# A change to a kernel

A Trainium2 kernel in raw Bass. Each change is traced through the code before it is run; then its result is given, and at the end why.

## The inputs

The reference program's inputs, by name, type and shape:

~~~text
x: float32 [6250, 256]
src: int32 [106250]
dst: int32 [106250]
edge_type_3: int32 [106250]
node_type_4: int32 [6250]
L0_gnn_W_Q: float32 [3, 4, 8, 32, 32]
L0_gnn_W_K: float32 [3, 4, 8, 32, 32]
L0_gnn_W_V: float32 [3, 4, 8, 32, 32]
L0_gnn_W_E: float32 [3, 3, 8, 32, 32]
L0_gnn_mu: float32 [3, 8, 3]
L0_gnn_Wo: float32 [3, 256, 256]
L0_gnn_bo: float32 [3, 256]
L0_gnn_ln1_g: float32 [3, 256]
L0_gnn_ln1_b: float32 [3, 256]
L0_gnn_ln2_g: float32 [3, 256]
L0_gnn_ln2_b: float32 [3, 256]
L0_gnn_w1: float32 [3, 256, 1024]
L0_gnn_b1: float32 [3, 1024]
L0_gnn_w2: float32 [3, 1024, 256]
L0_gnn_b2: float32 [3, 256]
L0_gnn_out_g: float32 [256]
L0_gnn_out_b: float32 [256]
L0_ffn_W_gat: float32 [256, 16]
L0_ffn_att_src: float32 [4, 4]
L0_ffn_att_dst: float32 [4, 4]
L0_ffn_b_gat: float32 [16]
L0_ffn_ln_gamma: float32 [16]
L0_ffn_ln_beta: float32 [16]
L0_ffn_W1: float32 [4, 256, 512]
L0_ffn_b1: float32 [4, 512]
L0_ffn_W2: float32 [4, 512, 256]
L0_ffn_b2: float32 [4, 256]
L0_ffn_edge_index: int32 [2, 131072]
~~~

## The kernel

This version passes the check below. Parts that the changes do not touch are left out, as marked.

~~~python
from contextlib import ExitStack
import concourse.bass as bass
from concourse import mybir
F32 = mybir.dt.float32
I32 = mybir.dt.int32
U32 = mybir.dt.uint32
BF16 = mybir.dt.bfloat16
ALU = mybir.AluOpType
ACT = mybir.ActivationFunctionType
AX = mybir.AxisListType
ds = bass.ds
P = 128
D = 256
HEADS, HD = 8, 32
# ... lines 15 to 18 left out
BUCKETS = 49
LAST = N - (BUCKETS - 1) * P
G = 8
GH, EXPERTS, GW = 4, 4, 16
MF = 512
DFF = 1024
AW = HEADS * (HD + 1)
KV = D + AW
NEG = -1.0e30
# ... lines 28 to 34 left out
    e.edges, e.per, e.tiles, e.group, e.groups = edges, per_partition, tiles, group, tiles // group
    e.steps, e.chunks = tiles // (2 * G), -(-tiles // P)
    return e
GNN = edge_shape(106250, 832, 4)
# ... lines 39 to 69 left out
    def at(self, sem, step, event=None, back=0):
        per = self.per_step[sem.name]
        return step * per + ((self.depth - back) * per + (per if event is None else event + 1))
# ... lines 73 to 82 left out
    k.ident = k.sb("ident", [P, P])
# ... lines 84 to 119 left out
def sort_edges(nc, k, name, e, src_in, dst_in, type_in, T):
    nc_, L, steps = nc, e.per, e.per // (2 * G)
    with Phase(nc, name) as f:
        pos = f.sb("pos", [P, L])
        pos_i = f.sb("pos_i", [P, L], I32)
        load = f.sb("load", [P, L, 4])
# ... lines 126 to 132 left out
        with ExitStack() as tmp:
# ... lines 134 to 142 left out
            tile_no, owner = sb("tile_no", [P, e.chunks]), sb("owner", [P, e.chunks])
# ... lines 144 to 149 left out
            with nc.Block() as block:
# ... lines 151 to 155 left out
                def _(sp):
# ... lines 157 to 166 left out
                    with nc.allow_non_contiguous_dma(reason="a few words"):
                        sp.dma_start(T.owner.rearrange("a (c p) -> (a p) c", p=P), owner_i[:]).then_inc(mapped, 16)
                    sp.wait_ge(mapped, 32)
                @block.tensor
                def _(pe):
                    pe.wait_ge(counted, 1)
                    nc.tensor.matmul(sums[:, 0:BUCKETS], k.tri[:], cnt[:], start=True, stop=True)
                    nc.tensor.matmul(sums[:, 64:64 + BUCKETS], k.ones[:], cnt[:], start=True, stop=True).then_inc(counted, 1)
                @block.vector
                def _(dve):
# ... lines 177 to 186 left out
                    V.memset(owner[:], 0.0).then_inc(filled, 1)
# ... lines 188 to 241 left out
                    V.tensor_copy(owner_i[:], owner[:]).then_inc(ranked, 1)
# ... lines 243 to 255 left out
        with nc.Block() as block:
            @block.vector
            def _(dve):
                V = nc.vector
                for g in range(2):
                    V.tensor_copy(stage_pos[g][:], pos_i[:, g * G:(g + 1) * G])
                    V.tensor_copy(stage_rec[g][:], load[:, g * G:(g + 1) * G, :]).then_inc(staged[g], 1)
                with dve.Fori(1, steps, 1) as i:
                    for g in range(2):
# ... lines 265 to 267 left out
                        V.tensor_copy(stage_rec[g][:], load[:, ds(i * 2 * G + g * G, G), :]).then_inc(staged[g], 1)
            @block.gpsimd
            def _(pool):
                with pool.Fori(0, steps, 1) as i:
                    for g in range(2):
                        pool.wait_ge(staged[g], i + 1 + CREDIT)
                        pool.sem_inc(issued, 1)
# ... lines 275 to 279 left out
                for g in range(2):
                    pool.wait_ge(written[g], 16 * G * steps)
def spread_edges(nc, k, name, e, T, gnn):
    with Phase(nc, name) as f:
        rec = f.pair("rec", [P, P, 4])
        rows = f.pair("rows", [P, P], BF16)
        last, reset = f.pair("last", [P, P]), f.pair("reset", [P, P])
# ... lines 287 to 291 left out
        with nc.Block() as block:
# ... lines 293 to 303 left out
            def _(dve):
# ... lines 305 to 308 left out
                for c, n in chunks:
                    g = c % 2
                    dve.wait_ge(loaded[g], 16 * (c // 2 + 1))
                    if c >= 2:
                        dve.wait_ge(stored[g], (16 * (HEADS + 1) if gnn else 16) * (c // 2))
# ... lines 314 to 344 left out
            def _(act):
# ... lines 346 to 352 left out
                for g in range(2):
                    act.wait_ge(stored[g], (16 * (HEADS + 1) if gnn else 16) * ((e.chunks + 1 - g) // 2))
class Step:
    def __init__(self, i, g, unroll, total):
        self.i, self.g, self.unroll, self.total = i, g, unroll, total
    def n(self, d=0):
        return self.i * self.unroll + (self.g + d)
    def slot(self, d=0):
        return (self.g + d) % self.unroll
    def turn(self, d=0):
        return self.i + (self.g + d) // self.unroll
    def real(self, d=0):
        return not isinstance(self.i, int) or 0 <= self.n(d) < self.total
def steps(eng, total, unroll, lead, lag, body):
    for g in range(-lead, unroll):
        body(Step(0, g, unroll, total))
    with eng.Fori(1, total // unroll - 1, 1) as i:
        for g in range(unroll):
            body(Step(i, g, unroll, total))
    for g in range(unroll + lag):
        body(Step(total // unroll - 1, g, unroll, total))
class Norm:
    def __init__(self, nc, k, f, name):
        self.nc, self.k = nc, k
        self.stats, self.mv, self.rstd = f.pair(name + "_stats", [P, 6]), f.pair(name + "_mv", [P, 2]), f.pair(name + "_rstd", [P, 1])
        self.measured, self.rooted = f.sem(name + "_measured"), f.sem(name + "_rooted")
    def moments(self, dve, g, x, eps=1e-5):
# ... lines 380 to 384 left out
        nc.vector.tensor_single_scalar(self.mv[g][:, 1:2], self.mv[g][:, 1:2], eps, op=ALU.add).then_inc(self.measured, 1)
    def root(self, pool, g, s):
        pool.wait_ge(self.measured, s + 1 + CREDIT)
        self.nc.gpsimd.tensor_tensor(self.rstd[g][:], self.mv[g][:, 1:2], self.k.power[:], ALU.pow).then_inc(self.rooted, 1)
# ... lines 389 to 391 left out
class PairNorm:
    def __init__(self, nc, k, f, name):
        self.nc, self.k, self.f = nc, k, f
        self.stats, self.mv, self.rstd = f.pair(name + "_stats", [P, 2, 6]), f.pair(name + "_mv", [P, 2, 2]), f.pair(name + "_rstd", [P, 2])
        self.measured, self.rooted = f.sem(name + "_measured"), f.sem(name + "_rooted")
    def moments(self, dve, r, x, eps=1e-5):
        V = self.nc.vector
# ... lines 399 to 404 left out
        V.tensor_single_scalar(self.mv[r][:, :, 1], self.mv[r][:, :, 1], eps, op=ALU.add).then_inc(self.measured, 1)
    def root(self, pool, r, n):
        pool.wait_ge(self.measured, self.f.at(self.measured, n))
        self.nc.gpsimd.tensor_tensor(self.rstd[r][:], self.mv[r][:, :, 1], self.k.power[:].to_broadcast([P, 2]), ALU.pow).then_inc(self.rooted, 1)
# ... lines 409 to 414 left out
def first_norm(nc, k):
    with Phase(nc, "first") as f:
# ... lines 417 to 420 left out
        with nc.Block() as block:
# ... lines 422 to 443 left out
            def _(act):
                with act.Fori(0, NODE_TILES // 2, 1) as i:
                    for g in range(2):
                        act.wait_ge(done, i * 2 + g + 1 + CREDIT)
                        act.dma_start(rows_of(k.X, i * 2 + g), y[g][:]).then_inc(stored[g], 16)
                for g in range(2):
                    act.wait_ge(stored[g], 16 * (NODE_TILES // 2) + 16)
def project(nc, k, l):
    QKV = 3 * HD
    with Phase(nc, "project") as f:
# ... lines 454 to 469 left out
        with nc.Block() as block:
            @block.sync
            def _(sp):
# ... lines 473 to 481 left out
                sp.dma_start(mu[:].rearrange("p h t -> p (h t)"),
                             k.mu[ds(l, 1), :, :].rearrange("a h t -> a (h t)").to_broadcast([P, HEADS * EDGE_TYPES])).then_inc(weights, 16)
                def body(st):
                    if st.real(2):
                        n, r = st.n(2), st.slot(2)
                        sp.wait_ge(masked, f.at(masked, n, back=2))
                        sp.dma_start(xt[r][:], rows_of(k.X, n)).then_inc(loaded[r], 16)
# ... lines 489 to 497 left out
            def _(dve):
# ... lines 499 to 506 left out
                def body(st):
                    if st.real(1):
                        n, r = st.n(1), st.slot(1)
                        dve.wait_ge(loaded[r], st.turn(1) * 16 + 16)
# ... lines 511 to 515 left out
                    if st.real(-1):
# ... lines 517 to 520 left out
                        V.tensor_copy(kp[r][:, 1:EDGE_TYPES, D:KV], kp[r][:, 0, D:KV].unsqueeze(1).to_broadcast([P, EDGE_TYPES - 1, AW]))
                        dve.wait_ge(k_product, f.at(k_product, n))
                        for half in range(2):
                            V.tensor_tensor(kp[r][:, :, half * P:(half + 1) * P].rearrange("p t (h e) -> p t h e", e=HD),
                                            kp_ps[:, half, 0:EDGE_TYPES * P].rearrange("p (t h e) -> p t h e", t=EDGE_TYPES, e=HD),
                                            mu[:, half * 4:(half + 1) * 4, :].rearrange("p h t -> p t h").unsqueeze(3)
                                            .to_broadcast([P, EDGE_TYPES, 4, HD]), ALU.mult)
                        dve.drain().then_inc(k_scaled, 1)
                steps(dve, NODE_TILES, 2, 1, 1, body)
            @block.tensor
            def _(pe):
                T = nc.tensor
                pe.wait_ge(weights, 16 * 21)
                def body(st):
                    if st.real(-1):
# ... lines 536 to 538 left out
                        for half in range(2):
                            op = T.transpose(kT_ps[:, half * P:(half + 1) * P], kk[r][:, half * P:(half + 1) * P], k.ident[:])
                        op.then_inc(k_turned, 1)
                    if st.real(1):
# ... lines 543 to 545 left out
                        for h in range(HEADS):
                            op = T.transpose(xT_ps[:, h, :], xm[r][:, h, :, :].rearrange("p t d -> p (t d)"), k.ident[:])
# ... lines 548 to 556 left out
                    if st.real(1):
# ... lines 558 to 560 left out
                        for h in range(HEADS):
                            op = T.matmul(qkv_ps[:, h // 4, (h % 4) * QKV:(h % 4 + 1) * QKV], xmT[r][:, h, :], wb[:, h, :], start=True, stop=True)
                        op.then_inc(product, 1)
                steps(pe, NODE_TILES, 2, 1, 1, body)
            @block.scalar
            def _(act):
                A = nc.scalar
                act.wait_ge(zeroed, 1)
                def body(st):
                    if st.real(1):
                        n, r = st.n(1), st.slot(1)
                        act.wait_ge(turned, f.at(turned, n))
                        act.wait_ge(product, f.at(product, n, back=2))
                        A.copy(xmT[r][:, 0:4, :], xT_ps[:, 0:4, :])
                        A.copy(xmT[r][:, 4:8, :], xT_ps[:, 4:8, :])
                        act.drain().then_inc(copied, 1)
                        act.wait_ge(product, f.at(product, n))
                        act.wait_ge(k_turned, f.at(k_turned, n, back=2))
                        A.copy(kk[r][:].rearrange("p (a h d) -> p a h d", a=2, d=HD), heads(qkv_ps, 1))
                        A.copy(k.q_all[:, ds(n * D, D)].rearrange("p (a h d) -> p a h d", a=2, d=HD), heads(qkv_ps, 0))
                        act.wait_ge(stored[r], st.turn(1) * 16 + 16)
                        A.copy(kp[r][:, 0, D:KV].rearrange("p (a h d) -> p a h d", a=2, d=HD + 1)[:, :, :, 0:HD], heads(qkv_ps, 2))
                        act.drain().then_inc(taken, 1)
                steps(act, NODE_TILES, 2, 1, 0, body)
def load_owners(eng, owner, s, regs):
    eng.load(regs, owner[0:1, ds(s * G, G)])
    return [eng.snap(r, min_val=0, max_val=BUCKETS - 1) for r in regs]
def one_hots(nc, k, dve, T, s, g, dst_rows, to_node, to_edge):
    nc.vector.tensor_scalar(to_edge[g][:], dst_rows[g][:], k.iota_p[:], None, ALU.is_equal)
    nc.vector.tensor_tensor(to_node[g][:], T.rel[:, ds(s * G, G)].unsqueeze(2).to_broadcast([P, G, P]),
                            k.iota_row[:].unsqueeze(1).to_broadcast([P, G, P]), ALU.is_equal)
def attend(nc, k, T):
    e, R = GNN, 4
    B = e.group
    ROWS = B * HEADS
    with Phase(nc, "attend", R) as f:
        def ring(name, shape, dt=F32, n=R):
            return [f.sb(f"{name}{r}", shape, dt) for r in range(n)]
        stage, dst_rows, resets = ring("stage", [P, B], I32), ring("dst_rows", [P, B * P], BF16), ring("resets", [ROWS, P])
        kv = ring("kv", [P, B, KV])
        qs = ring("qs", [P, D])
        to_edge, to_node = ring("to_edge", [P, B * P]), ring("to_node", [P, B, P])
# ... lines 603 to 609 stand in the diff
        go, turns, fell = f.sem("go"), f.sem("turns"), f.sem("fell")
        cleared = f.dma_sem("cleared")
        q_taken, hot, hot_turned, hot_copied, scored, s_turned, ran, r_turned, topped = (
            f.sem(n) for n in ("q_taken", "hot", "hot_turned", "hot_copied", "scored", "s_turned", "ran", "r_turned", "topped"))
        at_nodes, merged, dropped, brought, shifted, weighed, scaled, summed, added = (
            f.sem(n) for n in ("at_nodes", "merged", "dropped", "brought", "shifted", "weighed", "scaled", "summed", "added"))
        queried, multiplied = f.sem("queried", 2), f.sem("multiplied", 2)
        f.start()
        with nc.Block() as block:
            @block.sync
            def _(sp):
                def body(st):
                    s, r = st.n(), st.slot()
                    sp.wait_ge(hot, f.at(hot, s, back=R))
                    sp.dma_start(dst_rows[r][:], T.rows[ds(s * B, B), :].rearrange("(a t) e -> a (t e)", a=1)
                                 .to_broadcast([P, B * P])).then_inc(rows_in[r], 16)
                    sp.wait_ge(scored, f.at(scored, s, back=R))
                    sp.dma_start(stage[r][:], T.idx_k[:, ds(s * B, B)]).then_inc(staged[r], 16)
                    sp.wait_ge(ran, f.at(ran, s, back=R))
                    sp.dma_start(resets[r][:], T.resets[ds(s * B, B), :, :].rearrange("t h e -> (t h) e")).then_inc(resets_in[r], 16)
                steps(sp, e.groups, R, 0, 0, body)
            @block.gpsimd
            def _(pool):
                pool.wait_ge(cleared, 1)
                def body(st):
                    s, r = st.n(), st.slot()
                    pool.wait_ge(staged[r], st.turn() * 16 + 16)
                    pool.sem_inc(go, 1)
                    pool.wait_ge(summed, f.at(summed, s, back=R))
                    pool.sem_inc(go, 1)
                    for t in range(B):
                        pool.indirect_dma_start(out=kv[r][:, t, :], out_offset=None, in_=k.KT,
                                                in_offset=bass.IndirectOffsetOnAxis(ap=stage[r][:, t:t + 1], axis=0),
                                                bounds_check=N * EDGE_TYPES - 1, oob_is_err=False).then_inc(gathered[r], 16)
                steps(pool, e.groups, R, 0, 0, body)
            @block.vector
            def _(dve):
                V = nc.vector
                for r in range(R):
                    V.memset(kv[r][:], 0.0)
                V.memset(k.a_all[:], 0.0)
# ... lines 651 to 759 stand in the diff
                        pe.wait_ge(hot_copied, f.at(hot_copied, n, back=1))
# ... lines 761 to 809 stand in the diff
    FC = DFF // P
    PAIRS = NODE_TILES // 2
    with Phase(nc, "finish") as f:
        wo, w1, w2 = f.sb("wo", [P, 2, D]), f.sb("w1", [P, 2, DFF]), f.sb("w2", [P, FC, D])
        b1 = f.sb("b1", [P, FC])
        rows = {n: f.sb(n, [P, 2, D]) for n in ("bo", "g1", "s1", "b2", "g2", "s2")}
        den, at = f.pair("den", [P, 2, HEADS]), f.pair("at", [P, 2, D])
        aT = f.pair("aT", [P, 2, 2, P])
        xt, y, x1, y2, z = (f.pair(n, [P, 2, D]) for n in ("xt", "y", "x1", "y2", "z"))
        x1T, hT = f.pair("x1T", [P, 2, 2, P]), f.sb("hT", [P, FC, 2 * P])
        norm1, norm2 = PairNorm(nc, k, f, "norm1"), PairNorm(nc, k, f, "norm2")
        turn_ps = f.ps("turn_ps", [P, 2, 2, D])
        aT_ps = turn_ps[:, :, 0, :].rearrange("p g (c n) -> p g c n", n=P)
        o_ps = turn_ps[:, :, 1, :]
        h_ps = f.ps("h_ps", [P, FC, 2 * P])
        y_ps = f.ps("y_ps", [P, 2, 512])
        weights, loaded, stored = f.dma_sem("weights"), f.dma_pair("loaded"), f.store_pair("stored")
        divided, a_turned, a_copied, projected, attended = (
            f.sem(x) for x in ("divided", "a_turned", "a_copied", "projected", "attended"))
        x_ready, x_turned, x_copied, contracted, finished, read = (
            f.sem(x) for x in ("x_ready", "x_turned", "x_copied", "contracted", "finished", "read"))
        hidden, activated = f.sem("hidden", FC // 2), f.sem("activated", FC // 2)
        f.start()
        with nc.Block() as block:
            @block.sync
            def _(sp):
                one = ds(l, 1)
                for to, of in ((wo[:], k.Wo[one, :, :].rearrange("a (c p) n -> p (a c) n", p=P)),
                               (w1[:], k.w1[one, :, :].rearrange("a (c p) n -> p (a c) n", p=P)),
                               (w2[:], k.w2[one, :, :].rearrange("a (c p) n -> p (a c) n", p=P))):
                    sp.dma_start(to, of).then_inc(weights, 16)
# ... lines 841 to 845 left out
                def body(st):
                    n, r = st.n(), st.slot()
                    sp.wait_ge(attended, f.at(attended, n, back=2))
                    sp.dma_start(xt[r][:], k.X[ds(n * 2 * P, 2 * P), :].rearrange("(g p) c -> p g c", p=P)).then_inc(loaded[r], 16)
                steps(sp, PAIRS, 2, 0, 0, body)
            @block.gpsimd
            def _(pool):
                def body(st):
# ... lines 854 to 857 left out
                steps(pool, PAIRS, 2, 1, 0, body)
            @block.vector
            def _(dve):
                V = nc.vector
                dve.wait_ge(weights, 16 * 16)
                def body(st):
                    if st.real(1):
                        n, r = st.n(1), st.slot(1)
                        sums = k.a_all[:, ds(n * 2 * AW, 2 * AW)].rearrange("p (x e) -> p x e", e=HD + 1)
                        V.tensor_single_scalar(den[r][:].rearrange("p g h -> p (g h)"), sums[:, :, HD], 1e-10, op=ALU.add)
# ... lines 868 to 871 left out
                        V.tensor_tensor(at[r][:].rearrange("p g (h e) -> p (g h) e", e=HD), sums[:, :, 0:HD],
                                        den[r][:].rearrange("p g h -> p (g h)").unsqueeze(2).to_broadcast([P, 2 * HEADS, HD]), ALU.mult).then_inc(divided, 1)
                        dve.wait_ge(loaded[r], st.turn(1) * 16 + 16)
# ... lines 875 to 882 left out
                        V.tensor_tensor(x1[r][:], x1[r][:], rows["g1"][:], ALU.mult)
# ... lines 884 to 888 left out
                    if st.real():
                        n, r = st.n(), st.slot()
                        dve.wait_ge(contracted, f.at(contracted, n))
                        V.tensor_tensor(y2[r][:], y_ps[:, :, 0:D], y2[r][:], ALU.add).then_inc(read, 1)
                        dve.drain()
                        norm2.moments(dve, r, y2[r])
                        dve.wait_ge(stored[r], st.turn() * 16 + 16)
# ... lines 896 to 902 left out
            def _(pe):
                T = nc.tensor
                pe.wait_ge(weights, 16 * 16)
                def body(st):
# ... lines 907 to 948 left out
            def _(act):
                A = nc.scalar
                act.wait_ge(weights, 16 * 16)
                def body(st):
# ... lines 953 to 961 left out
                    if st.real(1):
# ... lines 963 to 965 left out
                        A.copy(aT[r][:], aT_ps).then_inc(a_copied, 1)
                    if st.real(1):
# ... lines 968 to 970 left out
                        A.copy(x1T[r][:].rearrange("p a g n -> p g a n"), aT_ps).then_inc(x_copied, 1)
                    if st.real():
                        n, r = st.n(), st.slot()
                        act.wait_ge(finished, f.at(finished, n))
                        act.dma_start(k.X[ds(n * 2 * P, 2 * P), :].rearrange("(g p) c -> p g c", p=P), z[r][:]).then_inc(stored[r], 16)
# ... lines 976 to 978 left out
def route_inputs(nc, k):
    PAIRS = NODE_TILES // 2
    ROW = GW + GH
    with Phase(nc, "inputs") as f:
# ... lines 983 to 993 left out
        with nc.Block() as block:
            @block.sync
            def _(sp):
                sp.dma_start(wg[:], k.W_gat.rearrange("(c p) n -> p c n", p=P)).then_inc(weights, 16)
                for n, w in enumerate((k.att_src, k.att_dst)):
                    sp.dma_start(att[:, n, :], w.rearrange("(a h) e -> a (h e)", a=1).to_broadcast([P, GW])).then_inc(weights, 16)
                sp.dma_start(og[:], k.out_g.rearrange("(a n) -> a n", a=1).to_broadcast([P, D])).then_inc(weights, 16)
                sp.dma_start(ob[:], k.out_b.rearrange("(a n) -> a n", a=1).to_broadcast([P, D])).then_inc(weights, 16)
                with sp.Fori(0, PAIRS, 1) as i:
                    for g in range(2):
                        s = i * 2 + g
                        sp.wait_ge(ready, s + 1)
                        sp.dma_start(xt[g][:], rows_of(k.X, s)).then_inc(loaded[g], 16)
# ... lines 1007 to 1077 left out
            def _(act):
                with act.Fori(0, PAIRS, 1) as i:
                    for g in range(2):
# ... lines 1081 to 1083 left out
                        nc.scalar.copy(xT[g][:], xT_ps[:, g, 0:2, :]).then_inc(copied, 1)
# ... lines 1085 to 1092 left out
def route_maxima(nc, k, T):
    e, ROW = GAT, GW + GH
    with Phase(nc, "maxima") as f:
# ... lines 1096 to 1102 left out
        gathered, rows_in = f.dma_pair("gathered"), f.dma_pair("rows_in")
# ... lines 1104 to 1106 left out
        with nc.Block() as block:
            @block.sync
            def _(sp):
                with sp.Fori(0, e.steps, 1) as i:
                    for g in range(2):
                        s = i * 2 + g
                        sp.wait_ge(compared, s + 1)
                        sp.dma_start(dst_rows[g][:], T.rows[ds(s * G, G), :].rearrange("(a t) e -> a (t e)", a=1)
                                     .to_broadcast([P, G * P])).then_inc(rows_in[g], 16)
            @block.gpsimd
            def _(pool):
                with pool.Fori(0, e.steps, 1) as i:
                    for g in range(2):
                        s = i * 2 + g
                        pool.wait_ge(staged, s + 1 + CREDIT)
                        pool.sem_inc(issued, 1)
                        pool.wait_ge(spread, f.at(spread, s, back=2))
                        pool.sem_inc(issued, 1)
                        pool.wait_ge(kept, s + 1)
                        pool.sem_inc(issued, 1)
                        for t in range(G):
                            pool.indirect_dma_start(out=gb[g][:, t, :], out_offset=None, in_=k.HT,
                                                    in_offset=bass.IndirectOffsetOnAxis(ap=stage[g][:, t:t + 1], axis=0)
                                                    ).then_inc(gathered[g], 16)
            @block.vector
            def _(dve):
# ... lines 1133 to 1138 left out
                regs = [dve.alloc_register(f"max_owner{t}") for t in range(G)]
                with dve.Fori(0, e.steps, 1) as i:
                    for g in range(2):
# ... lines 1142 to 1144 left out
                        V.tensor_scalar(other[g][:].rearrange("p t e -> p (t e)"), dst_rows[g][:], k.iota_p[:], NEG,
                                        ALU.not_equal, ALU.mult).then_inc(compared, 1)
                        dve.wait_ge(gathered[g], (i + 1) * (16 * G))
                        V.tensor_copy(stage[g][:], T.idx_v[:, ds(s * G + 2 * G, G)]).then_inc(staged, 1)
                        dve.drain()
                        for t in range(G):
                            dve.wait_ge(spread, f.at(spread, s, t))
                            V.tensor_tensor(term[t % 2][:], spread_ps[:, t % 4, :].rearrange("p (h e) -> p h e", e=P),
                                            other[g][:, t, :].unsqueeze(1).to_broadcast([P, GH, P]), ALU.add).then_inc(masked, 1)
# ... lines 1154 to 1161 left out
            def _(act):
                with act.Fori(0, e.steps, 1) as i:
                    for g in range(2):
                        s = i * 2 + g
                        act.wait_ge(gathered[g], (i + 1) * (16 * G))
                        nc.scalar.copy(k.g_all[:, ds(s * G * ROW, G * ROW)], gb[g][:].rearrange("p t r -> p (t r)")).then_inc(kept, 1)
            @block.tensor
            def _(pe):
                with pe.Fori(0, e.steps, 1) as i:
                    for g in range(2):
                        s = i * 2 + g
                        pe.wait_ge(gathered[g], (i + 1) * (16 * G))
# ... lines 1174 to 1179 left out
def route_sums(nc, k, T):
    e, ROW, ALL = GAT, GW + GH, NODE_TILES
    with Phase(nc, "route") as f:
        dst_rows = f.pair("dst_rows", [P, G * P], BF16)
        to_node, to_edge = f.pair("to_node", [P, G, P]), f.pair("to_edge", [P, G * P])
# ... lines 1185 to 1188 left out
        back_ps, sum_ps = f.ps("back_ps", [P, 512]), f.ps("sum_ps", [P, 512])
        rows_in = f.dma_pair("rows_in")
        own_ready, own_exp, hot, fetched, formed, weighed, scaled, summed, added, fetched_read = (
            f.sem(x) for x in ("own_ready", "own_exp", "hot", "fetched", "formed", "weighed", "scaled", "summed", "added", "fetched_read"))
# ... lines 1193 to 1195 left out
        with nc.Block() as block:
            @block.sync
            def _(sp):
                with sp.Fori(0, e.steps, 1) as i:
                    for g in range(2):
                        s = i * 2 + g
                        sp.wait_ge(hot, s + 1)
                        sp.dma_start(dst_rows[g][:], T.rows[ds(s * G, G), :].rearrange("(a t) e -> a (t e)", a=1)
                                     .to_broadcast([P, G * P])).then_inc(rows_in[g], 16)
            @block.vector
            def _(dve):
# ... lines 1207 to 1230 left out
                regs = [dve.alloc_register(f"route_owner{t}") for t in range(G)]
                with dve.Fori(0, e.steps, 1) as i:
                    for g in range(2):
# ... lines 1234 to 1236 left out
                        dve.wait_ge(summed, s + 1)
# ... lines 1238 to 1247 left out
                        V.tensor_tensor(t_[:], t_[:], back[:, :, GH:2 * GH], ALU.subtract).then_inc(formed, 1)
                        dve.wait_ge(weighed, s + 1 + CREDIT)
                        V.tensor_tensor(wv[g][:, :, 0:GW].rearrange("p t (h x) -> p t h x", x=EXPERTS),
                                        rows[:, :, 0:GW].rearrange("p t (h x) -> p t h x", x=EXPERTS),
                                        wv[g][:, :, GW:ROW].unsqueeze(3).to_broadcast([P, G, GH, EXPERTS]), ALU.mult).then_inc(scaled, 1)
                        dve.wait_ge(summed, s + 1 + CREDIT)
                        for t in range(G):
                            a = k.gs_all[:, ds(owners[t] * ROW, ROW)]
                            V.tensor_tensor(a, a, sum_ps[:, t * ROW:(t + 1) * ROW], ALU.add)
                            if t == G - 1:
                                dve.drain().then_inc(added, 1)
# ... lines 1259 to 1261 left out
            def _(act):
                act.wait_ge(own_ready, 1 + CREDIT)
                nc.scalar.activation(own[:], own[:], ACT.Exp).then_inc(own_exp, 1)
                with act.Fori(0, e.steps, 1) as i:
                    for g in range(2):
                        s = i * 2 + g
                        act.wait_ge(formed, s + 1 + CREDIT)
                        act.wait_ge(summed, s + 1)
                        nc.scalar.activation(wv[g][:, :, GW:ROW], terms[g][:], ACT.Exp).then_inc(weighed, 1)
            @block.tensor
            def _(pe):
                regs = [pe.alloc_register(f"route_owner{t}") for t in range(G)]
# ... lines 1274 to 1288 left out
def route_gates(nc, k):
    ROW, ALL = GW + GH, NODE_TILES
    with Phase(nc, "gates") as f:
# ... lines 1292 to 1297 left out
        weights, var_ready, rooted, shifted, exps = f.dma_sem("weights"), f.sem("var_ready"), f.sem("rooted"), f.sem("shifted"), f.sem("exps")
# ... lines 1299 to 1358 left out
def experts(nc, k):
    PAIRS, MC = NODE_TILES // 2, MF // P
    with Phase(nc, "experts") as f:
# ... lines 1362 to 1373 left out
        contracted, added = f.sem("contracted", EXPERTS), f.sem("added", EXPERTS)
        f.start()
        with nc.Block() as block:
# ... lines 1377 to 1445 left out
            def _(act):
                A = nc.scalar
# ... lines 1448 to 1466 left out
def program(nc, A):
# ... lines 1468 to 1475 left out
    with ExitStack() as ctx:
        k.sb = lambda name, shape, dt=F32: ctx.enter_context(nc.sbuf_tensor(name, shape, dt))
        def dram(name, shape, dt=F32):
            return nc.dram_tensor(name, shape, dt).ap()
        k.XP, k.X, k.X2, k.XN, k.XO = (dram(n, [NPAD, D]) for n in ("x_padded", "x_layer", "x_residual", "x_routed", "x_out"))
# ... lines 1481 to 1500 left out
            k.q_all, k.a_all = sb("q_all", [P, NODE_TILES * D]), sb("a_all", [P, NODE_TILES * AW])
            k.m_all = sb("m_all", [P, NODE_TILES * HEADS])
# ... lines 1503 to 1584 left out
~~~

## The check

Each version is built for the chip and then run in the instruction-level simulator with its race detector on. The run must end, and the outputs must be finite and agree with the reference within bounds. A version can fail by a data race, a semaphore race, a deadlock, NaN or inf, wrong values, a read of memory that it has not written, or a refusal by the build. The simulator fills memory that was never written with NaN and refuses most reads of bytes that still belong to an earlier tile.

## Change 1, to the kernel above

~~~diff
--- before.py
+++ after.py
@@ -603,7 +603,7 @@
         sg, run, tops = ring("sg", [P, B, HEADS]), ring("run", [ROWS, P]), ring("tops", [P, B, HEADS + 1])
         absent, mv, gm = ring("absent", [P, B]), ring("mv", [P, B, HEADS]), ring("gm", [P, HEADS])
         mn, drop, shift, ws = ring("mn", [P, HEADS]), ring("drop", [P, HEADS]), ring("shift", [P, B, HEADS]), ring("ws", [P, B, HEADS])
-        scaled_down = ring("scaled_down", [P, HEADS, HD + 1])
+        scaled_down = ring("scaled_down", [P, HEADS, HD + 1], n=2)
         q_ps = f.ps("q_ps", [P, 2, 2, D])
         hot_ps, sT_ps, run_ps, top_ps, m_ps, sum_ps = (f.ps(n, [P, 512]) for n in ("hot_ps", "sT_ps", "run_ps", "top_ps", "m_ps", "sum_ps"))
         gathered, rows_in, resets_in, staged = ([f.dma_sem(f"{n}{r}") for r in range(R)] for n in ("gathered", "rows_in", "resets_in", "staged"))
@@ -651,109 +651,125 @@
                 V.memset(k.m_all[:], -1e9)
                 dve.drain().then_inc(cleared, 1)
                 regs = [dve.alloc_register(f"attend_owner{r}") for r in range(R)]
+                def owner_of(r):
+                    return dve.snap(regs[r], min_val=0, max_val=BUCKETS - 1)
+                def sums_of(r):
+                    return k.a_all[:, ds(owner_of(r) * AW, AW)].rearrange("p (h e) -> p h e", e=HD + 1)
                 def body(st):
-                    s = st.n()
                     if st.real():
-                        dve.load([regs[st.slot()]], T.owner[0:1, ds(s, 1)])
-                    if st.real(-1):
-                        n, r = st.n(-1), st.slot(-1)
+                        dve.load([regs[st.slot()]], T.owner[0:1, ds(st.n(), 1)])
+                    if st.real(-2):
+                        n, r = st.n(-2), st.slot(-2)
                         dve.wait_ge(brought, f.at(brought, n))
                         V.tensor_tensor(shift[r][:].rearrange("p t h -> p (t h)"), sg[r][:].rearrange("p t h -> p (t h)"),
                                         m_ps[:, 0:ROWS], ALU.subtract).then_inc(shifted, 1)
-                    if st.real(1):
-                        n, r = st.n(1), st.slot(1)
-                        dve.wait_ge(gathered[r], st.turn(1) * (16 * B) + 16 * B)
-                        for j in range(2):
-                            dve.wait_ge(queried, f.at(queried, n, j))
-                            V.tensor_tensor(kv[r][:, 2 * j:2 * j + 2, 0:D], q_ps[:, j, :, :], kv[r][:, 2 * j:2 * j + 2, 0:D],
-                                            ALU.mult).then_inc(multiplied, 1)
+                    if st.real(-1):
+                        n, r = st.n(-1), st.slot(-1)
+                        dve.wait_ge(r_turned, f.at(r_turned, n))
+                        V.tensor_tensor(tops[r][:, :, 0:HEADS], run_ps[:, 0:ROWS].rearrange("p (t h) -> p t h", h=HEADS),
+                                        T.last[:, ds(n * B, B)].unsqueeze(2).to_broadcast([P, B, HEADS]), ALU.mult)
+                        V.tensor_copy(tops[r][:, :, HEADS], T.last[:, ds(n * B, B)])
+                        dve.drain().then_inc(topped, 1)
+                    if st.real(-3):
+                        n, r = st.n(-3), st.slot(-3)
+                        dve.wait_ge(dropped, f.at(dropped, n))
+                        V.tensor_tensor(scaled_down[r % 2][:], sums_of(r), drop[r][:].unsqueeze(2).to_broadcast([P, HEADS, HD + 1]), ALU.mult)
+                    if st.real():
+                        n, r = st.n(), st.slot()
+                        dve.wait_ge(gathered[r], st.turn() * (16 * B) + 16 * B)
+                        dve.wait_ge(queried, f.at(queried, n, 0))
+                        V.tensor_tensor(kv[r][:, 0:2, 0:D], q_ps[:, 0, :, :], kv[r][:, 0:2, 0:D], ALU.mult).then_inc(multiplied, 1)
+                    if st.real(-3):
+                        n, r = st.n(-3), st.slot(-3)
+                        dve.drain()
+                        dve.wait_ge(summed, f.at(summed, n))
+                        V.tensor_tensor(sums_of(r), scaled_down[r % 2][:], sum_ps[:, 0:AW].rearrange("p (h e) -> p h e", e=HD + 1), ALU.add).then_inc(added, 1)
+                    if st.real(-2):
+                        r = st.slot(-2)
+                        V.tensor_copy(k.m_all[:, ds(owner_of(r) * HEADS, HEADS)], mn[r][:])
+                    if st.real():
+                        n, r = st.n(), st.slot()
+                        dve.wait_ge(queried, f.at(queried, n, 1))
+                        V.tensor_tensor(kv[r][:, 2:4, 0:D], q_ps[:, 1, :, :], kv[r][:, 2:4, 0:D], ALU.mult).then_inc(multiplied, 1)
+                    at = top_ps[:, 0:B * (HEADS + 1)].rearrange("p (t h) -> p t h", h=HEADS + 1)
+                    if st.real(-1):
+                        n, r = st.n(-1), st.slot(-1)
+                        dve.wait_ge(at_nodes, f.at(at_nodes, n))
+                        V.tensor_scalar(absent[r][:], at[:, :, HEADS], -1.0, -NEG, ALU.add, ALU.mult)
+                    dve.drain()
+                    if st.real():
+                        r = st.slot()
+                        V.tensor_reduce(sg[r][:].rearrange("p t h -> p (t h)"), kv[r][:, :, 0:D].rearrange("p t (h e) -> p t h e", e=HD),
+                                        AX.X, ALU.add).then_inc(scored, 1)
+                    if st.real(-1):
+                        r = st.slot(-1)
+                        V.tensor_tensor(mv[r][:], at[:, :, 0:HEADS], absent[r][:].unsqueeze(2).to_broadcast([P, B, HEADS]), ALU.add)
+                        dve.drain()
+                        V.tensor_reduce(gm[r][:], mv[r][:].rearrange("p t h -> p h t"), AX.X, ALU.max)
                     if st.real(-2):
                         n, r = st.n(-2), st.slot(-2)
-                        owner = dve.snap(regs[r], min_val=0, max_val=BUCKETS - 1)
-                        a = k.a_all[:, ds(owner * AW, AW)].rearrange("p (h e) -> p h e", e=HD + 1)
-                        dve.wait_ge(dropped, f.at(dropped, n))
-                        V.tensor_tensor(scaled_down[r][:], a, drop[r][:].unsqueeze(2).to_broadcast([P, HEADS, HD + 1]), ALU.mult)
-                        dve.drain()
-                        dve.wait_ge(summed, f.at(summed, n))
-                        V.tensor_tensor(a, scaled_down[r][:], sum_ps[:, 0:AW].rearrange("p (h e) -> p h e", e=HD + 1), ALU.add).then_inc(added, 1)
+                        dve.wait_ge(weighed, f.at(weighed, n))
+                        v = kv[r][:, :, D:KV].rearrange("p t (h e) -> p t h e", e=HD + 1)
+                        V.tensor_tensor(v, v, ws[r][:].unsqueeze(3).to_broadcast([P, B, HEADS, HD + 1]), ALU.mult).then_inc(scaled, 1)
+                    if st.real(-1):
+                        r = st.slot(-1)
+                        m = k.m_all[:, ds(owner_of(r) * HEADS, HEADS)]
+                        dve.drain()
+                        V.tensor_tensor(mn[r][:], m, gm[r][:], ALU.max).then_inc(merged, 1)
+                        dve.drain()
+                        V.tensor_tensor(drop[r][:], m, mn[r][:], ALU.subtract).then_inc(fell, 1)
                     if st.real():
-                        r = st.slot()
-                        dve.wait_ge(s_turned, f.at(s_turned, s))
+                        n, r = st.n(), st.slot()
+                        dve.wait_ge(s_turned, f.at(s_turned, n))
                         dve.wait_ge(resets_in[r], st.turn() * 16 + 16)
                         V.tensor_tensor_scan(run[r][:], resets[r][:], sT_ps[0:ROWS, 0:P], NEG, ALU.add, ALU.max).then_inc(ran, 1)
-                    dve.drain()
-                    if st.real(-1):
-                        r = st.slot(-1)
-                        owner = dve.snap(regs[r], min_val=0, max_val=BUCKETS - 1)
-                        V.tensor_copy(k.m_all[:, ds(owner * HEADS, HEADS)], mn[r][:])
-                    if st.real(1):
-                        r = st.slot(1)
-                        V.tensor_reduce(sg[r][:].rearrange("p t h -> p (t h)"), kv[r][:, :, 0:D].rearrange("p t (h e) -> p t h e", e=HD),
-                                        AX.X, ALU.add).then_inc(scored, 1)
                     if st.real(2):
                         n, r = st.n(2), st.slot(2)
                         dve.wait_ge(rows_in[r], st.turn(2) * 16 + 16)
                         dve.wait_ge(brought, f.at(brought, n, back=R))
                         V.tensor_scalar(to_edge[r][:], dst_rows[r][:], k.iota_p[:], None, ALU.is_equal).then_inc(hot, 1)
-                    if st.real():
-                        r = st.slot()
-                        dve.wait_ge(r_turned, f.at(r_turned, s))
-                        V.tensor_tensor(tops[r][:, :, 0:HEADS], run_ps[:, 0:ROWS].rearrange("p (t h) -> p t h", h=HEADS),
-                                        T.last[:, ds(s * B, B)].unsqueeze(2).to_broadcast([P, B, HEADS]), ALU.mult)
-                        V.tensor_copy(tops[r][:, :, HEADS], T.last[:, ds(s * B, B)])
-                        dve.drain().then_inc(topped, 1)
-                    if st.real(-1):
-                        n, r = st.n(-1), st.slot(-1)
-                        dve.wait_ge(weighed, f.at(weighed, n))
-                        v = kv[r][:, :, D:KV].rearrange("p t (h e) -> p t h e", e=HD + 1)
-                        V.tensor_tensor(v, v, ws[r][:].unsqueeze(3).to_broadcast([P, B, HEADS, HD + 1]), ALU.mult).then_inc(scaled, 1)
-                    if st.real():
-                        r = st.slot()
-                        owner = dve.snap(regs[r], min_val=0, max_val=BUCKETS - 1)
-                        m = k.m_all[:, ds(owner * HEADS, HEADS)]
-                        dve.wait_ge(at_nodes, f.at(at_nodes, s))
-                        at = top_ps[:, 0:B * (HEADS + 1)].rearrange("p (t h) -> p t h", h=HEADS + 1)
-                        V.tensor_scalar(absent[r][:], at[:, :, HEADS], -1.0, -NEG, ALU.add, ALU.mult)
-                        dve.drain()
-                        V.tensor_tensor(mv[r][:], at[:, :, 0:HEADS], absent[r][:].unsqueeze(2).to_broadcast([P, B, HEADS]), ALU.add)
-                        dve.drain()
-                        V.tensor_reduce(gm[r][:], mv[r][:].rearrange("p t h -> p h t"), AX.X, ALU.max)
-                        dve.drain()
-                        V.tensor_tensor(mn[r][:], m, gm[r][:], ALU.max).then_inc(merged, 1)
-                        dve.drain()
-                        V.tensor_tensor(drop[r][:], m, mn[r][:], ALU.subtract).then_inc(fell, 1)
-                steps(dve, e.groups, R, 2, 2, body)
+                steps(dve, e.groups, R, 2, 3, body)
             @block.scalar
             def _(act):
                 A = nc.scalar
                 reg = act.alloc_register("attend_q_owner")
                 def body(st):
-                    if st.real(3):
-                        n, r = st.n(3), st.slot(3)
-                        act.load([reg], T.owner[0:1, ds(n, 1)])
-                        owner = act.snap(reg, min_val=0, max_val=BUCKETS - 1)
-                        act.wait_ge(queried, f.at(queried, n, back=R))
-                        A.copy(qs[r][:], k.q_all[:, ds(owner * D, D)]).then_inc(q_taken, 1)
-                    if st.real(-1):
-                        n, r = st.n(-1), st.slot(-1)
+                    if st.real(-2):
+                        n, r = st.n(-2), st.slot(-2)
                         act.wait_ge(shifted, f.at(shifted, n))
                         act.wait_ge(scaled, f.at(scaled, n, back=R))
                         A.activation(ws[r][:], shift[r][:], ACT.Exp).then_inc(weighed, 1)
                     if st.real(2):
                         n, r = st.n(2), st.slot(2)
+                        act.load([reg], T.owner[0:1, ds(n, 1)])
+                        owner = act.snap(reg, min_val=0, max_val=BUCKETS - 1)
+                        act.wait_ge(queried, f.at(queried, n, back=R))
+                        A.copy(qs[r][:], k.q_all[:, ds(owner * D, D)]).then_inc(q_taken, 1)
                         act.wait_ge(hot_turned, f.at(hot_turned, n))
                         act.wait_ge(summed, f.at(summed, n, back=R))
                         A.copy(to_node[r][:].rearrange("p t n -> p (t n)"), hot_ps[:]).then_inc(hot_copied, 1)
-                    if st.real():
-                        r = st.slot()
-                        act.wait_ge(fell, f.at(fell, st.n()))
+                    if st.real(-1):
+                        n, r = st.n(-1), st.slot(-1)
+                        act.wait_ge(fell, f.at(fell, n))
                         A.activation(drop[r][:], drop[r][:], ACT.Exp).then_inc(dropped, 1)
-                steps(act, e.groups, R, 3, 1, body)
+                steps(act, e.groups, R, 2, 2, body)
             @block.tensor
             def _(pe):
                 T_ = nc.tensor
+                def bring_q(n, r, j):
+                    pe.wait_ge(multiplied, f.at(multiplied, n, j, back=1))
+                    for t in (2 * j, 2 * j + 1):
+                        op = T_.matmul(q_ps[:, j, t % 2, :], to_edge[r][:, t * P:(t + 1) * P], qs[r][:], start=True, stop=True)
+                    op.then_inc(queried, 1)
                 def body(st):
-                    s = st.n()
+                    if st.real(-1):
+                        n, r = st.n(-1), st.slot(-1)
+                        pe.wait_ge(topped, f.at(topped, n))
+                        pe.wait_ge(fell, f.at(fell, n, back=1))
+                        for t in range(B):
+                            op = T_.matmul(top_ps[:, t * (HEADS + 1):(t + 1) * (HEADS + 1)], to_node[r][:, t, :], tops[r][:, t, :],
+                                           start=True, stop=True)
+                        op.then_inc(at_nodes, 1)
                     if st.real(2):
                         n, r = st.n(2), st.slot(2)
                         pe.wait_ge(hot, f.at(hot, n))
@@ -761,49 +777,39 @@
                         for t in range(B):
                             op = T_.transpose(hot_ps[:, t * P:(t + 1) * P], to_edge[r][:, t * P:(t + 1) * P], k.ident[:])
                         op.then_inc(hot_turned, 1)
-                    if st.real():
-                        r = st.slot()
-                        pe.wait_ge(ran, f.at(ran, s))
-                        pe.wait_ge(topped, f.at(topped, s, back=1))
-                        pe.sem_inc(turns, 1)
-                        T_.transpose(run_ps[:, 0:ROWS], run[r][:], k.ident[0:ROWS, 0:ROWS]).then_inc(r_turned, 1)
-                    if st.real(2):
-                        n, r = st.n(2), st.slot(2)
-                        pe.wait_ge(q_taken, f.at(q_taken, n))
-                        for j in range(2):
-                            pe.wait_ge(multiplied, f.at(multiplied, n, j, back=1))
-                            for t in (2 * j, 2 * j + 1):
-                                op = T_.matmul(q_ps[:, j, t % 2, :], to_edge[r][:, t * P:(t + 1) * P], qs[r][:], start=True, stop=True)
-                            op.then_inc(queried, 1)
                     if st.real(1):
                         n, r = st.n(1), st.slot(1)
+                        pe.wait_ge(q_taken, f.at(q_taken, n))
+                        bring_q(n, r, 0)
+                    if st.real():
+                        n, r = st.n(), st.slot()
                         pe.wait_ge(scored, f.at(scored, n))
                         pe.wait_ge(ran, f.at(ran, n, back=1))
                         pe.sem_inc(turns, 1)
                         T_.transpose(sT_ps[0:ROWS, 0:P], sg[r][:].rearrange("p t h -> p (t h)"), k.ident[:]).then_inc(s_turned, 1)
-                    if st.real():
-                        r = st.slot()
-                        pe.wait_ge(topped, f.at(topped, s))
-                        pe.wait_ge(fell, f.at(fell, s, back=1))
-                        for t in range(B):
-                            op = T_.matmul(top_ps[:, t * (HEADS + 1):(t + 1) * (HEADS + 1)], to_node[r][:, t, :], tops[r][:, t, :],
-                                           start=True, stop=True)
-                        op.then_inc(at_nodes, 1)
+                    if st.real(1):
+                        bring_q(st.n(1), st.slot(1), 1)
                     if st.real(-1):
                         n, r = st.n(-1), st.slot(-1)
+                        pe.wait_ge(merged, f.at(merged, n))
+                        pe.wait_ge(shifted, f.at(shifted, n, back=1))
+                        for t in range(B):
+                            op = T_.matmul(m_ps[:, t * HEADS:(t + 1) * HEADS], to_edge[r][:, t * P:(t + 1) * P], mn[r][:], start=True, stop=True)
+                        op.then_inc(brought, 1)
+                    if st.real():
+                        n, r = st.n(), st.slot()
+                        pe.wait_ge(ran, f.at(ran, n))
+                        pe.wait_ge(topped, f.at(topped, n, back=1))
+                        pe.sem_inc(turns, 1)
+                        T_.transpose(run_ps[:, 0:ROWS], run[r][:], k.ident[0:ROWS, 0:ROWS]).then_inc(r_turned, 1)
+                    if st.real(-2):
+                        n, r = st.n(-2), st.slot(-2)
                         pe.wait_ge(scaled, f.at(scaled, n))
                         pe.wait_ge(added, f.at(added, n, back=1))
                         for t in range(B):
                             op = T_.matmul(sum_ps[:, 0:AW], to_node[r][:, t, :], kv[r][:, t, D:KV], start=(t == 0), stop=(t == B - 1))
                         op.then_inc(summed, 1)
-                    if st.real():
-                        r = st.slot()
-                        pe.wait_ge(merged, f.at(merged, s))
-                        pe.wait_ge(shifted, f.at(shifted, s, back=1))
-                        for t in range(B):
-                            op = T_.matmul(m_ps[:, t * HEADS:(t + 1) * HEADS], to_edge[r][:, t * P:(t + 1) * P], mn[r][:], start=True, stop=True)
-                        op.then_inc(brought, 1)
-                steps(pe, e.groups, R, 2, 1, body)
+                steps(pe, e.groups, R, 2, 2, body)
 def row_of(w, l):
     return w[ds(l, 1), :].to_broadcast([P, w.shape[1]])
 def finish_layer(nc, k, l):
~~~

### Trace

1. Hunks in order.
   - Allocation: `scaled_down` goes from a ring of 4 to `n=2`, SBUF `[P, HEADS, HD + 1]`, indexed `r % 2`.
   - DVE: `owner_of` and `sums_of` are new helpers. The body is reordered over lags 0 to 3 and leads 2. It touches `shift`, `tops`, `scaled_down`, `kv`, `k.a_all`, `k.m_all`, `absent`, `sg`, `mv`, `gm`, `mn`, `drop`, `run`, `to_edge`, and the banks `m_ps`, `run_ps`, `sum_ps`, `q_ps`, `top_ps`, `sT_ps`. The driver becomes `steps(dve, e.groups, R, 2, 3, body)`.
   - ACT: the copy to `qs` moves from lead 3 to lead 2, `weighed` to lag 2 and `dropped` to lag 1. The driver becomes lead 2, lag 2.
   - PE: `bring_q` is split into two halves at lead 1. `s_turned` moves from lead 1 to lead 0, `at_nodes` and `brought` to lag 1, `summed` to lag 2. The driver becomes lead 2, lag 2.

2. Semaphore arithmetic. `Phase(nc, "attend", R)` has R = 4, and `at` returns `step * per + ((self.depth - back) * per + ...)`. For `hot`, one event per step, `f.at(hot, n)` is n + 4 + 1. How the phase starts its semaphores is left out. The printed uses fix the meaning, though: `sp.wait_ge(hot, f.at(hot, s, back=R))` asks for s + 1 and guards the slot used four groups earlier, so the count starts with four credits. `f.at(hot, n)` therefore means that group n's own increment has happened. It must, because the transposes that follow read `to_edge[r]` of group n.

3. `scaled_down` with two slots. Is a slot overwritten while still read? Group n writes `scaled_down[r % 2]` in DVE step n + 3, and the add that reads it is in the same step, after `dve.drain()`. The next writer of that slot is group n + 2, two DVE steps later on the same engine, with drains between. Two slots suffice.

4. Owner registers. `dve.load([regs[st.slot()]], ...)` at step s fills slot s % 4. The oldest reader is `sums_of(r)` at lag 3, slot (s − 3) % 4, which is reloaded only at step s + 1. No register is rewritten before its last use.

5. DVE order within step s, with its waits:
   - shift(s−2) on `brought`; tops(s−1) on `r_turned`; scaled_down(s−3) on `dropped`;
   - first half of the product(s) on `gathered` and `queried` event 0; add(s−3) on `summed`; second half on `queried` event 1;
   - absent(s−1) on `at_nodes`; drain; reduce to `sg`(s), which increments `scored`;
   - mv and gm(s−1); kv scaling (s−2) on `weighed`; mn and drop(s−1);
   - scan(s) on `s_turned`(s), which increments `ran`;
   - last, `V.tensor_scalar(to_edge[r][:], ...)` for group s + 2, which increments `hot`.

6. PE order within step s:
   - at_nodes(s−1) on `topped`, `fell`;
   - hot transposes of group s + 2, on `pe.wait_ge(hot, f.at(hot, n))` and on `hot_copied`;
   - `bring_q` half 0 of group s + 1;
   - transpose of `sg`(s), on `scored`, which increments `s_turned`;
   - half 1 of group s + 1; brought(s−1); r_turned(s); summed(s−2).

7. Prologue, step −2 (`st.real(2)` gives n = 0). DVE waits for `rows_in[0]` at turn 0, value 16, writes `to_edge0` and increments `hot`, which goes from 4 to 5. PE waits for 0 + 5 = 5 and passes, and its `hot_copied` wait at back=1 is met by credit. It transposes into `hot_ps`. ACT takes `qs0`, then waits for `hot_turned`(0), then copies `to_node0`. The wait for `summed` at back=4 is met by credit. All engines advance.

8. Step −1. DVE writes `to_edge1`, and `hot` goes to 6. PE waits for n = 1, value 6, and for `hot_copied` of group 0; both come. Then `st.real(1)` is true with n = 0: half 0 needs `q_taken`(0), given in ACT step −2, and `multiplied` at back=1, met by credit. `st.real()` is false, and half 1 of group 0 follows. `queried` for group 0 is complete.

9. Step 0, DVE. All lagged branches are unreal, since `n(-1)` is −1 and so on. `gathered[0]` reaches 64 from the pool, whose waits are on `staged` and on credited `summed`. Both halves are multiplied, a drain separates them from the reduce, and `scored` goes to group 0. The race question between `kv` writes and the reduce closes at that drain. Next comes `dve.wait_ge(s_turned, f.at(s_turned, n))` with n = 0. Only PE increments `s_turned`, after the transpose of `sg0`.

10. Step 0, PE. at_nodes is unreal. The next branch is `st.real(2)`, n = 2: `pe.wait_ge(hot, f.at(hot, n))` asks for 2 + 5 = 7. `hot` stands at 6, by steps 7 and 8. The only increment to 7 is the `to_edge` write for group 2, which stands in DVE step 0 after the scan of group 0. The scan is held for `s_turned`(0), and that transpose stands in PE step 0 after the `hot` wait.

11. Could either side slip past? The Trainium skill's PSUM page calls the VectorE queue strict FIFO. Its TensorE page lets only LDWEIGHTS move ahead of running matmuls, with matmuls in program order. The held `to_edge` write and the held `sg` transpose are both behind a wait in their own stream. Could another engine raise `hot` or `s_turned`? ACT and the pool increment neither in their printed bodies. ACT in step 0 takes `qs2` and then waits for `hot_turned`(2), itself behind PE's wait, so it adds no escape. SP only waits on `hot`.

12. Why the old order did not close this loop: there the transpose of `sg` was under `st.real(1)`, so `s_turned`(0) was issued in PE step −1, before the wait for group 2's `hot`. The move to `st.real()` puts it one step later while the `hot` wait stays at lead 2 ahead of it, and the scan still precedes the `to_edge` write.

13. Remaining places, briefly. ACT's `drop` exponent waits for `fell`(n), and DVE's read waits for `dropped`(n). `m_ps` is rewritten after `shifted` back=1, and `sum_ps` after `added` back=1. `drop` slots are four apart, with the reader at lag 3 on DVE. No new operand breaks an engine rule: DVE reads at most one PSUM tensor per instruction here. Nothing before step 0 looks unordered.

14. Weighing. The cycle DVE scan(0) → `s_turned`(0) → PE `hot`(2) → DVE `to_edge`(2) → DVE scan(0) exists on every schedule and is met in the first real step of the attend phase. The forecast is a hang.

Verdict before the run: it deadlocks (chance of passing: 3 in 100).

### Result

The version deadlocked.

~~~text
DeadlockException: Deadlock detected!
simulate(): machine quiescent with 5 timeline(s) still parked — deadlock:
  The program has branches, so an instruction said to be still to come may never run.
  Core 0: ACT is stuck at I-3096 (EventSemaphore, just before kernel.py:750): attend_hot_turned (Sem166) is 6 and must be >= 7. PL I-1710 (EventSemaphore) adds 4 on each pass of its loop, and PL is stuck in that loop at I-1972; 12 more instructions would add to it.
  Core 0: PL is stuck at I-1972 (EventSemaphore, just before kernel.py:641): attend_summed (Sem180) is 4 and must be >= 5. PE I-3468 (Matmult, kernel.py:810) would add 1, but comes 66 instructions after I-3377, where PE is stuck; 12 more instructions would add to it.
  Core 0: DVE is stuck at I-2131 (EventSemaphore, just before kernel.py:725): attend_s_turned (Sem169) is 4 and must be >= 5. PL I-1713 (EventSemaphore) adds 4 on each pass of its loop, and PL is stuck in that loop at I-1972; 12 more instructions would add to it.
  Core 0: PE is stuck at I-3377 (EventSemaphore, just before kernel.py:778): attend_hot (Sem165) is 6 and must be >= 7. DVE I-2117 (TensorScalarPtr, kernel.py:730) adds 1 on each pass of its loop, and DVE is stuck in that loop at I-2131; 12 more instructions would add to it.
  Core 0: SP is stuck at I-7872 (FusedRegOps, just before kernel.py:629): attend_ran (Sem170) is 4 and must be >= 5. PL I-1714 (EventSemaphore) adds 4 on each pass of its loop, and PL is stuck in that loop at I-1972; 12 more instructions would add to it.
~~~

## Trying a fix

Step 10 found it. PE's line shows `attend_hot` at 6, needing 7 for group 2; DVE's shows `attend_s_turned` at 4, needing 5 for group 0. The `to_edge` write placed after the scan closes the circle; placing it before the scan's wait opens it.

~~~diff
--- before.py
+++ after.py
@@ -719,4 +719,9 @@
                         dve.drain()
                         V.tensor_tensor(drop[r][:], m, mn[r][:], ALU.subtract).then_inc(fell, 1)
+                    if st.real(2):
+                        n, r = st.n(2), st.slot(2)
+                        dve.wait_ge(rows_in[r], st.turn(2) * 16 + 16)
+                        dve.wait_ge(brought, f.at(brought, n, back=R))
+                        V.tensor_scalar(to_edge[r][:], dst_rows[r][:], k.iota_p[:], None, ALU.is_equal).then_inc(hot, 1)
                     if st.real():
                         n, r = st.n(), st.slot()
@@ -724,9 +729,4 @@
                         dve.wait_ge(resets_in[r], st.turn() * 16 + 16)
                         V.tensor_tensor_scan(run[r][:], resets[r][:], sT_ps[0:ROWS, 0:P], NEG, ALU.add, ALU.max).then_inc(ran, 1)
-                    if st.real(2):
-                        n, r = st.n(2), st.slot(2)
-                        dve.wait_ge(rows_in[r], st.turn(2) * 16 + 16)
-                        dve.wait_ge(brought, f.at(brought, n, back=R))
-                        V.tensor_scalar(to_edge[r][:], dst_rows[r][:], k.iota_p[:], None, ALU.is_equal).then_inc(hot, 1)
                 steps(dve, e.groups, R, 2, 3, body)
             @block.scalar
~~~

Before its scan in step s, DVE now writes `to_edge` for group s + 2. That write needs `brought` of group s - 2, given in PE step s - 1, so PE passes `hot` and reaches `s_turned`. Slots and counts stay as they were. Apart from the one on `rows_in`, every other wait traced points to an earlier step or an earlier place in the same one. The risk left is a race or a phase boundary that the early hang hid. Chance of passing: 88 in 100.

The patched version passed the check.

The run confirms that the `to_edge` write ahead of the scan lets the phase end, with no race and values within bounds; the patched version was not run on a chip. The patch cures the fault and keeps the lags, leads and two `scaled_down` slots. It gives up one placement: the scan, and so `ran`, now stands behind the waits for `rows_in` and `brought`. No second place needed mending.

## Why change 1 failed

Each engine takes its own waits in program order, so no increment may stand behind a wait that needs that same increment first. The rule comes from the code's order and semaphore counts. Before the change both waits stood in the same order, but the `sg` transpose ran one step ahead, under `st.real(1)`. The Trainium skill's page on debugging hangs lists unsatisfiable semaphore waits as a cause, so a chip would hang too (not run).

The trace in hindsight. Steps 10 and 11 decided it, and the run that deadlocked bears out their counts. One claim is too wide: step 9, "Only PE increments `s_turned`". The message has PL I-1713 add 4 to it on each pass of its loop; PL is stuck in that loop, so the cycle stands. The four credits that step 2 inferred from the printed uses, the start code being left out, are borne out by those adds. Step 5 leaves out the `k.m_all` copy between the add and the second product, which is immaterial. Step 12 rightly names the one-step shift of the transpose as what closed the loop. The patched version keeps that shift and removes the cycle from DVE's side.

To carry over. When a software-pipelined body moves a producer to a later step while an earlier wait on the same engine keeps its lead, run the first full step on every engine in the chain of waits with real group numbers, and check that each wait's producer is not behind a wait that depends on it.
